# A change to a kernel

A Trainium2 kernel in Tile for eight cores. Each change is traced through the code before it is run; then its result is given, and at the end why.

## The inputs

From the reference program:

~~~python
kernel_name = 'mk_macaron_d1_jaxref_r4_0c7779'
~~~

The reference program's inputs, by name, type and shape, before any split over the cores:

~~~text
L0_attn_x: bfloat16 [4, 1024, 256]
L0_attn_W_dq: bfloat16 [256, 64]
L0_attn_W_uq: bfloat16 [64, 256]
L0_attn_W_dkv: bfloat16 [256, 64]
L0_attn_W_uk: bfloat16 [64, 256]
L0_attn_W_uv: bfloat16 [64, 256]
L0_attn_W_o: bfloat16 [256, 256]
L0_ffn_gate_weight: bfloat16 [8, 256]
L0_ffn_gate_up_proj: bfloat16 [8, 512, 256]
L0_ffn_down_proj: bfloat16 [8, 256, 256]
L0_ffn_similarity_matrix: bfloat16 [8, 8]
~~~

## The kernel

This version passes the check below.

~~~python
from collections import deque
import numpy as np
import concourse.bass as bass
from concourse import mybir
F16 = mybir.dt.float16
BF = mybir.dt.bfloat16
F32 = mybir.dt.float32
U32 = mybir.dt.uint32
ALU = mybir.AluOpType
ACT = mybir.ActivationFunctionType
AX = mybir.AxisListType
GROUPS = [list(range(8))]
BIG = 60000.0
def input_shard_spec():
    every = ("core_a", "core_b", "hbm")
    return {
        "L0_attn_x": (("core_a", "core_b"), None, None),
        "L0_ffn_gate_up_proj": (every, None, None),
        "L0_ffn_down_proj": (every, None, None),
    }
class K:
    pass
def load_consts(k):
    nc, cp = k.nc, k.cp
    g, d = k.ins["L0_ffn_gate_up_proj"], k.ins["L0_ffn_down_proj"]
    k.wg = k.wp.tile([128, 4, 256], BF, tag="wng", name="wg", bufs=4)
    nc.sync.dma_start(out=k.wg[:], in_=g[0].rearrange("(t p) h -> p t h", p=128))
    cst = np.zeros((128, 521), np.float16)
    cst[:, 0:128] = np.eye(128)
    cst[:, 256:264] = np.arange(8)
    cst[16::32, 264] = 1.0
    for q in range(64):
        cst[q, 265 + q : 521 : 64] = 1.0
    cc = cp.tile([128, 521], F16, name="cst")
    nc.scalar.dma_start(out=cc[:], in_=nc.inline_tensor(cst, name="c_cst")[:, :])
    pid = nc.partition_id()
    k.par = pid % 2
    k.bat = pid // 2
    x = k.ins["L0_attn_x"]
    k.x = cp.tile([128, 4, 256], BF, name="x")
    xv = x[0].rearrange("(t i p) d -> p i t d", t=4, i=128, p=2)
    nc.sync.dma_start(out=k.x[:, 0:2], in_=xv[bass.ds(k.par, 1), :, 0:2].squeeze(0))
    nc.scalar.dma_start(out=k.x[:, 2:4], in_=xv[bass.ds(k.par, 1), :, 2:4].squeeze(0))
    k.wd = k.wp.tile([128, 2, 256], BF, tag="wng", name="wd", bufs=4)
    k.mine = k.wp.tile([128, 3, 512], BF, tag="wng", name="mine", bufs=4)
    nc.sync.dma_start(out=k.wd[:], in_=d[0].rearrange("(t p) f -> p t f", p=128))
    k.id16 = cc[:, 0:128]
    k.sel = cc[:, 265:521]
    k.idb = cp.tile([128, 128], BF, name="idb")
    nc.vector.tensor_copy(k.idb[:], k.id16)
    k.mhalf = cp.tile([128, 4], F32, name="mhalf")
    nc.vector.memset(k.mhalf[:], -0.5)
    warm = cp.tile([128, 4], F32, name="warm")
    nc.scalar.activation(warm[:], k.mhalf[:], ACT.Silu)
    k.Vaug = cp.tile([128, 8, 16, 17], F16, name="Vaug")
    nc.vector.memset(k.Vaug[:, :, :, 16:17], 1.0)
    k.P = []
    for T in range(4):
        p = cp.tile([128, 8, 4, 128], F16, name=f"P{T}")
        nc.vector.memset(p[:, 0, :, 0:64], 0.0)
        k.P.append(p)
    k.KT = cp.tile([128, 4, 4, 1024], F16, name="KT")
    k.L = []
    for T in range(4):
        q = cp.tile([128, 128], F16, name=f"L{T}")
        nc.vector.memset(q[:], 0.0)
        k.L.append(q)
    k.Wuk = cp.tile([64, 16, 32], BF, name="Wukp")
    k.Wuq = cp.tile([128, 16, 32], BF, name="Wuqp")
    nc.vector.memset(k.Wuk[:], 0.0)
    nc.vector.memset(k.Wuq[:], 0.0)
    k.zero = cp.tile([128, 512], F16, name="zero")
    nc.vector.memset(k.zero[:], 0.0)
    gw = cp.tile([8, 256], BF, name="gw")
    nc.scalar.dma_start(out=gw[:], in_=k.ins["L0_ffn_gate_weight"][:, :])
    k.sim = cp.tile([8, 8], BF, name="sim")
    nc.sync.dma_start(out=k.sim[:], in_=k.ins["L0_ffn_similarity_matrix"][:, :])
    k.gw = gw
    k.wgT = [cp.tile([128, 8, 512], BF, name=f"wgT{i}") for i in range(2)]
    k.wdT = cp.tile([128, 8, 512], BF, name="wdT")
    k.cc = cc
    k.id32 = cp.tile([8, 8], F32, name="id32")
    nc.vector.tensor_copy(k.id32[:], k.id16[0:8, 0:8])
    k.iota8 = cp.tile([128, 8], F32, name="iota8")
    nc.vector.tensor_copy(k.iota8[:], cc[:, 256:264])
    k.kbias = cp.tile([128, 1], F32, name="kbias")
    nc.vector.tensor_copy(k.kbias[:], cc[:, 264:265])
    k.ones = cp.tile([128, 16], F16, name="ones")
    nc.vector.memset(k.ones[:], 1.0)
def gate_T(k):
    nc, cp = k.nc, k.cp
    mean = cp.tile([8, 1], F32, name="gmean")
    nc.vector.tensor_reduce(mean[:], k.gw[:], axis=AX.X, op=ALU.add)
    nc.vector.tensor_scalar(mean[:], mean[:], 1.0 / 256, None, ALU.mult)
    gc = cp.tile([8, 256], F32, name="gc")
    nc.vector.tensor_scalar(gc[:], k.gw[:], mean[:], None, ALU.subtract)
    gh = cp.tile([8, 2, 256], F16, name="gh")
    nc.vector.tensor_copy(gh[:, 0], gc[:])
    nc.vector.tensor_tensor(gh[:, 1], gc[:], gh[:, 0], ALU.subtract)
    k.gT = cp.tile([128, 2, 2, 8], F16, name="gT")
    gp = k.sm.tile([128, 2, 2, 8], F16, tag="sm", name="gp")
    for i in range(2):
        for hk in range(2):
            nc.tensor.transpose(gp[:, i, hk], gh[:, i, 128 * hk : 128 * hk + 128], k.id16[0:8, 0:8])
    nc.vector.tensor_copy(k.gT[:], gp[:])
def clear_keys(k):
    for T in range(4):
        for g in range(4):
            k.nc.gpsimd.memset(k.KT[:, T, g].bitcast(F32), 0.0)
def attn_consts(k):
    nc, cp = k.nc, k.cp
    m = np.zeros((2, 128, 640), np.float16)
    q, kk = np.arange(64)[:, None], np.arange(128)[None, :]
    for p in range(2):
        one = np.where(2 * (kk % 64) + kk // 64 > 2 * q + p, -BIG, 0.0).astype(np.float16)
        m[p, 0:64, 256:384] = one
        m[p, 0:64, 384:512] = -BIG
        m[p, 64:128, 384:512] = one
        m[p, :, 512:640] = np.tile(one, (2, 1))
    mk = cp.tile([128, 640], F16, name="mask")
    mt = nc.inline_tensor(m, name="c_mask")
    nc.sync.dma_start(out=mk[:], in_=mt[bass.ds(k.par, 1), :, :].squeeze(0))
    k.mrow = mk[:, 0:512]
    k.maskq = mk[:, 512:640]
    k.Wd = cp.tile([128, 2, 128], BF, name="Wdc")
    nc.gpsimd.dma_start(out=k.Wd[:, :, 0:64], in_=k.ins["L0_attn_W_dkv"].rearrange("(t p) c -> p t c", p=128))
    nc.gpsimd.dma_start(out=k.Wd[:, :, 64:128], in_=k.ins["L0_attn_W_dq"].rearrange("(t p) c -> p t c", p=128))
    wuk = cp.tile([64, 256], BF, name="wuk")
    wuq = cp.tile([128, 256], BF, name="wuq")
    k.wuv = cp.tile([64, 256], BF, name="wuv")
    nc.sync.dma_start(out=wuk[:], in_=k.ins["L0_attn_W_uk"][:, :])
    nc.sync.dma_start(out=wuq[64:128, :], in_=k.ins["L0_attn_W_uq"][:, :])
    nc.sync.dma_start(out=k.wuv[:], in_=k.ins["L0_attn_W_uv"][:, :])
    k.wo = cp.tile([128, 2, 256], BF, name="wo")
    nc.sync.dma_start(out=k.wo[:], in_=k.ins["L0_attn_W_o"].rearrange("(t p) c -> p t c", p=128))
    nc.gpsimd.tensor_copy(k.Wuk[:, :, 0:16], wuk.rearrange("p (h d) -> p h d", d=16))
    nc.gpsimd.tensor_scalar(
        k.Wuq[64:128, :, 0:16], wuq[64:128, :].rearrange("p (h d) -> p h d", d=16), 0.25, 1.0, ALU.mult, ALU.mult
    )
def send_weights(k, part):
    nc = k.nc
    pg = k.mm.tile([128, 2, 2, 128], BF, tag="mm", name="pg")
    for i in range(2):
        for j in range(2):
            src = k.wd[:, j] if part == 2 else k.wg[:, part + 2 * j]
            nc.tensor.transpose(pg[:, i, j], src[:, 128 * i : 128 * i + 128], k.idb[:])
    mine = k.mine[:, part]
    (nc.scalar.copy if part == 1 else nc.vector.tensor_copy)(mine, pg.rearrange("p i j q -> p (i j q)"))
    every = k.wdT if part == 2 else k.wgT[part]
    with k.tc.collective(replica_groups=GROUPS, shared_outs=[every[:]], sems=1) as cc:
        inc = cc.remote_dma_broadcast_einops(every[:], mine, remote_sem=cc.sems[0], repeat="R p f -> S p R f")
        cc.wait_inc(cc.sems[0], inc, acquire=[every[:]])
class LN:
    def __init__(self, k, src, ts):
        nc, wp = k.nc, k.wp
        self.k, n = k, len(ts)
        mv = wp.tile([128, 2, 2], F32, name="mv", bufs=2)
        for i, t in enumerate(ts):
            st = wp.tile([128, 6], F32, name="st", bufs=2)
            nc.vector.bn_stats(st[:], src[:, t])
            nc.vector.bn_aggr(mv[:, i], st[:])
        rs = self.rs = wp.tile([128, 2], F32, name="rs", bufs=2)
        ve = wp.tile([128, 2], F32, name="ve", bufs=2)
        nc.vector.tensor_scalar(ve[:, 0:n], mv[:, 0:n, 1], 1e-5, None, ALU.add)
        self.pow = nc.gpsimd.tensor_tensor(rs[:, 0:n], ve[:, 0:n], k.mhalf[:, 0:n], ALU.pow)
        self.xh = wp.tile([128, 2, 256], F16, name="xh", bufs=2)
        for i, t in enumerate(ts):
            nc.vector.tensor_scalar(
                self.xh[:, i], src[:, t], mv[:, i, 0:1], rs[:, i : i + 1], ALU.subtract, ALU.mult
            )
        self.n = n
    def high(self, copy=None, into=None):
        self.hi = transposed(self.k, self.xh[:, 0 : self.n], F16, "hT", copy, into)
        return self
def transposed(k, xh, dt, name, copy=None, into=None):
    nc, n = k.nc, xh.shape[1]
    pt = k.sm.tile([128, 2, 128 * n], dt, tag="sm", name="lnpt")
    if into is None:
        xT = k.wp.tile([128, 2, 256], dt, name=name, bufs=2)
        into = xT[:, :, 0 : 128 * n]
    for hk in range(2):
        for t in range(n):
            nc.tensor.transpose(
                pt[:, hk, 128 * t : 128 * t + 128],
                xh[:, t, 128 * hk : 128 * hk + 128],
                k.id16 if dt == F16 else k.idb[:],
            )
    (copy or nc.vector.tensor_copy)(into, pt[:])
    return into
class Route:
    def __init__(self, k, src, ts, W, oh):
        assert list(ts) == list(range(ts[0], ts[0] + len(ts)))
        self.k, self.src, self.n, self.W, self.oh = k, src, len(ts), W, oh
        self.sl = slice(ts[0], ts[0] + len(ts))
    def split(self, fast=False):
        k, nc, n = self.k, self.k.nc, self.n
        if self.src.dtype == BF:
            return
        x = self.src[:, self.sl]
        self.hl = k.wp.tile([128, 2, 2, 256], F16, name="hl", bufs=1)
        hi, lo = self.hl[:, 0, 0:n], self.hl[:, 1, 0:n]
        if fast:
            nc.scalar.copy(hi, x)
            nc.vector.tensor_tensor(lo, x, hi, ALU.subtract)
        else:
            nc.gpsimd.tensor_copy(hi, x)
            nc.gpsimd.tensor_tensor(lo, x, hi, ALU.subtract)
    def turn(self, copy=None):
        k = self.k
        if self.src.dtype == BF:
            self.xT = [transposed(k, self.src[:, self.sl], BF, "rT")]
        else:
            self.xT = [transposed(k, self.hl[:, i, 0 : self.n], F16, "rT", copy) for i in range(2)]
    def choose(self):
        k, nc, wp, n, oh = self.k, self.k.nc, self.k.wp, self.n, self.oh
        lg = k.sm.tile([128, n, 8], F32, tag="sm", name="lg")
        terms = [(x, i) for x in self.xT for i in range(2)]
        for t in range(n):
            i_mm = 0
            for xT, i in terms:
                for hk in range(2):
                    nc.tensor.matmul(
                        lg[:, t],
                        lhsT=xT[:, hk, 128 * t : 128 * t + 128],
                        rhs=k.gT[:, i, hk],
                        start=i_mm == 0,
                        stop=i_mm == 2 * len(terms) - 1,
                    )
                    i_mm += 1
        ls = wp.tile([128, n, 8], F32, name="ls", bufs=2)
        nc.vector.tensor_copy(ls[:], lg[:])
        mx = self.mx = wp.tile([128, n, 8], F32, name="mx8", bufs=2)
        ix = wp.tile([128, n, 8], U32, name="ix8", bufs=2)
        for t in range(n):
            nc.vector.max(mx[:, t], ls[:, t])
        for t in range(n):
            nc.vector.max_index(ix[:, t], mx[:, t], ls[:, t])
        ixf = self.ixf = wp.tile([128, n, 2], F32, name="ixf", bufs=2)
        nc.vector.tensor_copy(ixf[:], ix[:, :, 0:2])
        self.io = k.iota8.unsqueeze(1).to_broadcast([128, n, 8])
        nc.vector.tensor_tensor(
            oh[:, self.sl], self.io, ixf[:, :, 0:1].to_broadcast([128, n, 8]), ALU.is_equal
        )
    def weigh(self, rs, WT):
        k, nc, wp, n = self.k, self.k.nc, self.k.wp, self.n
        df = wp.tile([128, n], F32, name="df", bufs=2)
        nc.gpsimd.tensor_tensor(df[:], self.mx[:, :, 1], self.mx[:, :, 0], ALU.subtract)
        nc.gpsimd.tensor_tensor(df[:], df[:], rs[:, 0:n], ALU.mult)
        th = wp.tile([128, n], F32, name="rth", bufs=2)
        nc.scalar.activation(th[:], df[:], ACT.Tanh, scale=0.5)
        oh2 = wp.tile([128, n, 8], F32, name="oh2", bufs=2)
        nc.vector.tensor_tensor(oh2[:], self.io, self.ixf[:, :, 1:2].to_broadcast([128, n, 8]), ALU.is_equal)
        w12 = wp.tile([128, n, 2], F32, name="w12", bufs=2)
        nc.gpsimd.tensor_scalar(w12[:, :, 0], th[:], -1.0, 1.0, ALU.mult, ALU.add)
        nc.gpsimd.tensor_scalar(w12[:, :, 1], th[:], 1.0, None, ALU.add)
        dn = wp.tile([128, n], F32, name="dn", bufs=2)
        nc.gpsimd.tensor_tensor(dn[:], w12[:, :, 0], w12[:, :, 1], ALU.add)
        nc.gpsimd.tensor_scalar(dn[:], dn[:], 1e-12, None, ALU.max)
        nc.vector.reciprocal(dn[:], dn[:])
        nc.gpsimd.tensor_tensor(w12[:], w12[:], dn.unsqueeze(2).to_broadcast([128, n, 2]), ALU.mult)
        nc.gpsimd.tensor_tensor(oh2[:], oh2[:], w12[:, :, 1:2].to_broadcast([128, n, 8]), ALU.mult)
        wa = wp.tile([128, n, 8], F32, name="wa", bufs=2)
        nc.gpsimd.tensor_tensor(
            wa[:], self.oh[:, self.sl], w12[:, :, 0:1].to_broadcast([128, n, 8]), ALU.mult
        )
        self.end = nc.gpsimd.tensor_tensor(self.W[:, self.sl], wa[:], oh2[:], ALU.add)
        pw = k.sm.tile([8, n, 128], F16, tag="sm", name="pw")
        for t in range(n):
            nc.tensor.transpose(pw[:, t], self.W[:, self.sl.start + t], k.id16)
        nc.vector.tensor_copy(WT[:, 128 * self.sl.start : 128 * self.sl.stop], pw.rearrange("p t q -> p (t q)"))
def primary_exchange(k, oh, name):
    nc, wp = k.nc, k.wp
    pc = k.sm.tile([16, 4, 8], F32, tag="sm", name="pc")
    nc.tensor.matmul(pc[:], lhsT=k.ones[:], rhs=oh[:], start=True, stop=True)
    cnt = wp.tile([16, 8], F32, name=name + "cnt")
    nc.vector.tensor_reduce(cnt[:], pc.rearrange("p t e -> p e t"), axis=AX.X, op=ALU.add)
    allc = wp.tile([16, 8, 8], F32, name=name + "allc")
    with k.tc.collective(replica_groups=GROUPS, shared_outs=[allc[:]], sems=1) as cc:
        inc = cc.remote_dma_broadcast_einops(allc[:], cnt[:], remote_sem=cc.sems[0], repeat="R p f -> S p R f")
        cc.wait_inc(cc.sems[0], inc, acquire=[allc[:]])
    tot = wp.tile([8, 8], F32, name=name + "tot")
    nc.vector.tensor_reduce(tot[:], allc[0:8].rearrange("p r e -> p e r"), axis=AX.X, op=ALU.add)
    prim = wp.tile([8, 8], F32, name=name + "prim")
    nc.gpsimd.tensor_scalar(prim[:], tot[:], 0.5, None, ALU.is_gt)
    pen = wp.tile([8, 8], F32, name=name + "pen")
    nc.gpsimd.tensor_scalar(pen[:], prim[:], -1.0, 1e30, ALU.add, ALU.mult)
    sm = wp.tile([8, 8], F32, name=name + "sm")
    nc.gpsimd.tensor_tensor(sm[:], k.sim[:], prim[:], ALU.mult)
    nc.gpsimd.tensor_tensor(sm[:], sm[:], pen[:], ALU.add)
    bm = wp.tile([8, 8], F32, name=name + "bm")
    bi = wp.tile([8, 8], U32, name=name + "bi")
    nc.vector.max(bm[:], sm[:])
    nc.vector.max_index(bi[:], bm[:], sm[:])
    bj = wp.tile([8, 1], F32, name=name + "bj")
    nc.gpsimd.tensor_copy(bj[:], bi[:, 0:1])
    pself = wp.tile([8, 8], F32, name=name + "pself")
    nc.gpsimd.tensor_tensor(pself[:], prim[:], k.id32[:], ALU.mult)
    own = wp.tile([8, 1], F32, name=name + "own")
    nc.vector.tensor_reduce(own[:], pself[:], axis=AX.X, op=ALU.add)
    cond = wp.tile([8, 1], F32, name=name + "cond")
    nc.gpsimd.tensor_scalar(cond[:], bm[:, 0:1], 0.7, None, ALU.is_ge)
    nown = wp.tile([8, 1], F32, name=name + "nown")
    nc.gpsimd.tensor_scalar(nown[:], own[:], -1.0, -1.0, ALU.add, ALU.mult)
    nc.gpsimd.tensor_tensor(cond[:], cond[:], nown[:], ALU.mult)
    mj = wp.tile([8, 8], F32, name=name + "mj")
    nc.vector.scalar_tensor_tensor(mj[:], k.iota8[0:8, :], bj[:, 0:1], k.id32[:], ALU.is_equal, ALU.subtract)
    nc.vector.scalar_tensor_tensor(mj[:], mj[:], cond[:, 0:1], k.id32[:], ALU.mult, ALU.add)
    mb = wp.tile([8, 8], F16, name=name + "mb")
    nc.vector.tensor_scalar(mb[:], mj[:], 0.25, None, ALU.mult)
    return mb
def moe_gu(k, xT, hu, e, silu):
    nc, wp = k.nc, k.wp
    pool, tag = (k.ep, "e") if silu and e % 3 == 2 else (k.mm, "mm")
    p = [pool.tile([128, 512], F32, tag=tag, name=n) for n in ("g", "u")]
    for s in range(2):
        for fh in range(2):
            for hk in range(2):
                nc.tensor.matmul(
                    p[s][:, 256 * fh : 256 * fh + 256],
                    lhsT=k.wgT[fh][:, e, 256 * hk + 128 * s : 256 * hk + 128 * s + 128],
                    rhs=xT[:, hk, :],
                    start=hk == 0,
                    stop=hk == 1,
                )
    ho = hu[:, e].rearrange("p a b -> p (a b)")
    if silu == 2:
        sg = wp.tile([128, 2, 512], F16, tag="th", name="sgu", bufs=3)
        nc.scalar.activation(sg[:, 0], p[0][:], ACT.Silu)
        nc.scalar.activation(sg[:, 1], p[1][:], ACT.Copy, scale=2.0)
        nc.vector.tensor_tensor(ho, sg[:, 0], sg[:, 1], ALU.mult)
        return
    if silu:
        sg = wp.tile([128, 512], F32, name="th", bufs=3)
        nc.scalar.activation(sg[:], p[0][:], ACT.Silu)
        nc.vector.scalar_tensor_tensor(ho, sg[:], 2.0, p[1][:], ALU.mult, ALU.mult)
        return
    th = wp.tile([128, 512], F32, name="th", bufs=3)
    nc.scalar.activation(th[:], p[0][:], ACT.Tanh, scale=0.5)
    hg = wp.tile([128, 512], F32, name="hg", bufs=2)
    nc.vector.scalar_tensor_tensor(hg[:], th[:], 1.0, p[0][:], ALU.add, ALU.mult)
    nc.vector.tensor_tensor(ho, hg[:], p[1][:], ALU.mult)
def moe_gu_pair(k, xT, hu, e, fh):
    nc, wp = k.nc, k.wp
    pool, tag = (k.ep, "e") if e % 4 else (k.mm, "mm")
    p = [pool.tile([128, 2, 256], F32, tag=tag, name=n) for n in ("g", "u")]
    for s in range(2):
        for i in range(2):
            for hk in range(2):
                nc.tensor.matmul(
                    p[s][:, i],
                    lhsT=k.wgT[fh][:, e + i, 256 * hk + 128 * s : 256 * hk + 128 * s + 128],
                    rhs=xT[:, hk, :],
                    start=hk == 0,
                    stop=hk == 1,
                )
    sg = wp.tile([128, 2, 256], F32, tag="th", name="sg", bufs=3)
    nc.scalar.activation(sg[:], p[0][:], ACT.Silu)
    nc.vector.scalar_tensor_tensor(hu[:, e : e + 2, fh], sg[:], 2.0, p[1][:], ALU.mult, ALU.mult)
def moe_gu_half(k, xT, hu, e, i):
    nc, wp = k.nc, k.wp
    o = slice(128 * i, 128 * i + 128)
    p = k.mm.tile([128, 2, 256], F32, tag="mm", name="gu")
    for s in range(2):
        for fh in range(2):
            for hk in range(2):
                nc.tensor.matmul(
                    p[:, s, 128 * fh : 128 * fh + 128],
                    lhsT=k.wgT[fh][:, e, 256 * hk + 128 * s : 256 * hk + 128 * s + 128],
                    rhs=xT[:, hk, o],
                    start=hk == 0,
                    stop=hk == 1,
                )
    sg = wp.tile([128, 256], F32, tag="th", name="sg", bufs=3)
    nc.scalar.activation(sg[:], p[:, 0], ACT.Silu)
    nc.vector.scalar_tensor_tensor(
        hu[:, e, :, o],
        sg.rearrange("p (f t) -> p f t", f=2),
        2.0,
        p[:, 1].rearrange("p (f t) -> p f t", f=2),
        ALU.mult,
        ALU.mult,
    )
def moe_wb(k, mb, WT, c):
    nc, wp = k.nc, k.wp
    wb = wp.tile([128, 8, 256], F16, tag="wnd", name="wb", bufs=2)
    for q in (3, 0, 1, 2):
        pb = k.mm.tile([128, 2, 256], F32, tag="mm", name="pb")
        for i in range(2):
            nc.tensor.matmul(
                pb[:, i], lhsT=mb[:, 2 * q + i : 2 * q + i + 1].to_broadcast([8, 128]), rhs=WT[:, 256 * c : 256 * c + 256], start=True, stop=True
            )
        nc.scalar.copy(wb[:, 2 * q : 2 * q + 2], pb[:])
    return wb
def moe_hw(k, hu, wb, on_pool):
    nc, wp = k.nc, k.wp
    hw = [None] * 8
    for e in sorted(range(8), key=lambda e: e not in on_pool):
        hw[e] = wp.tile([128, 2, 256], F16, name=f"hw{e}", bufs=1)
        eng = nc.gpsimd if e in on_pool else nc.vector
        eng.tensor_tensor(hw[e][:], hu[:, e], wb[:, e].unsqueeze(1).to_broadcast([128, 2, 256]), ALU.mult)
    return hw
def moe_down(k, hw, i, out, res):
    nc = k.nc
    acc = k.sm.tile([128, 256], F32, tag="sm", name="acc")
    for e in range(8):
        for fk in range(2):
            nc.tensor.matmul(
                acc[:],
                lhsT=hw[e][:, fk, 128 * i : 128 * i + 128],
                rhs=k.wdT[:, e, 256 * fk : 256 * fk + 256],
                start=e == 0 and fk == 0,
                stop=e == 7 and fk == 1,
            )
        if e % 2:
            yield 0.5
    nc.vector.tensor_tensor(out, acc[:], res, ALU.add)
def project_c(k, ln, c, i, cT, copy):
    nc, n = k.nc, 128 * ln.n
    pc = k.sm.tile([128, 256], F32, tag="sm", name="pcT")
    for hk in range(2):
        nc.tensor.matmul(pc[:, 0:n], lhsT=k.Wd[:, hk], rhs=ln.hi[:, hk, :], start=hk == 0, stop=hk == 1)
    copy(cT[:, c, 128 * i : 128 * i + n], pc[:, 0:n])
def exchange_c(k, cT, c, crecv):
    with k.tc.collective(replica_groups=GROUPS, shared_outs=[crecv[:]], sems=1) as cc:
        inc = cc.remote_dma_broadcast_einops(
            crecv[:], cT[0:64, c], remote_sem=cc.sems[0], repeat="R p f -> S p R f"
        )
        cc.wait_inc(cc.sems[0], inc, acquire=[crecv[:]])
def build_kv(k, crecv, c):
    nc, wp = k.nc, k.wp
    kvx = wp.tile([64, 4, 2, 64], F16, name="kvx", bufs=2)
    rv = crecv.rearrange("p (b r) f -> p b r f", r=2)[:, bass.ds(k.bat, 1)].squeeze(1)
    nc.gpsimd.tensor_copy(
        kvx.rearrange("p j r t -> p r j t"), rv.rearrange("p r (j t) -> p r j t", t=64)
    )
    kf = kvx.rearrange("p j r t -> p (j r t)")
    kd = crecv.rearrange("p (b r) (j t) -> p b j r t", r=2, t=64)[:, bass.ds(k.bat, 1)].squeeze(1)
    kn = wp.tile([128, 4, 512], F16, tag="wng", name="kn", bufs=4)
    for T in range(4):
        pk = k.mm.tile([128, 512], F32, tag="mm", name="pk")
        nc.tensor.matmul(
            pk[:], lhsT=k.Wuk[:, 4 * T : 4 * T + 4].rearrange("p h d -> p (h d)"), rhs=kd, start=True, stop=True
        )
        if T > 1 and c == 0:
            nc.vector.tensor_scalar(kn[:, T], pk[:], k.kbias[:], None, ALU.add)
        else:
            nc.scalar.activation(kn[:, T], pk[:], ACT.Identity, bias=k.kbias[:])
        if T < 2 and c == 0:
            for g in range(4):
                r = slice(32 * g, 32 * g + 32)
                nc.vector.tensor_copy(k.KT[r, T, g, 0:512], kn[r, T])
        if T == 3:
            for g in range(4):
                r = slice(32 * g, 32 * g + 32)
                o = 0 if c else 2
                nc.sync.dma_start(out=k.KT[r, o:4, g, 512 * c : 512 * c + 512], in_=kn[r, o:4])
    yield
    for q in range(2):
        pv = k.mm.tile([128, 2, 256], F32, tag="mm", name="pv")
        for i in range(2):
            o = 256 * q + 128 * i
            nc.tensor.matmul(pv[:, i], lhsT=kf[:, o : o + 128], rhs=k.wuv[:], start=True, stop=True)
        i = 4 * c + 2 * q
        nc.scalar.copy(k.Vaug[:, i : i + 2, :, 0:16], pv.rearrange("p i (h d) -> p i h d", d=16))
def project_q(k, cT, J, Ts, stop):
    nc = k.nc
    c, o, n = J // 2, 128 * (J % 2), len(Ts)
    pq = k.mm.tile([128, n, 128], F32, tag="mm", name="pq")
    for x, T in enumerate(Ts):
        nc.tensor.matmul(
            pq[:, x],
            lhsT=k.Wuq[64:128, 4 * T : 4 * T + 4].rearrange("p h d -> p (h d)"),
            rhs=cT[64:128, c, o : o + 128],
            start=x == 0,
            stop=stop and x == n - 1,
            skip_group_check=True,
        )
    return pq
def queries(k, cT, J):
    pq = project_q(k, cT, J, range(4), True)
    Q = k.wp.tile([128, 4, 128], F16, name="Q1", bufs=2)
    k.nc.scalar.copy(Q[:], pq[:])
    return Q
def queries_max(k, cT, J, Ts):
    nc, n = k.nc, len(Ts)
    pq = project_q(k, cT, J, Ts, False)
    for x, T in enumerate(Ts):
        nc.tensor.matmul(pq[:, x], lhsT=k.L[T][:], rhs=k.id16, start=False, stop=x == n - 1, skip_group_check=True)
    Q = k.wp.tile([128, 2, 128], F16, name="Q2", bufs=2)
    nc.scalar.copy(Q[:, 0:n], pq[:])
    return Q
def row_max(k, Q, J, Ts):
    nc, wp = k.nc, k.wp
    n = (2 * J + 2) * 128
    for T in Ts:
        for g in range(4):
            mt = wp.tile([128, 1], F32, name="mt", bufs=4)
            for s in range(0, n, 512):
                w = min(512, n - s)
                whole = s + w == n
                ps = k.mm.tile([128, 512], F32, tag="mm", name="p1")
                nc.tensor.matmul(ps[:, 0:w], lhsT=Q[:, T], rhs=k.KT[:, T, g, s : s + w], start=True, stop=True)
                junk = wp.tile([128, 512], F16, name="junk", bufs=2)
                nc.vector.tensor_tensor_reduce(
                    out=junk[:, 0:w],
                    in0=ps[:, 0:w],
                    in1=k.mrow[:, 512 - w : 512] if whole else k.zero[:, 0:w],
                    scale=-1.0,
                    scalar=mt[:] if s else 3.0e38,
                    op0=ALU.add,
                    op1=ALU.min,
                    accum_out=k.L[T][:, 32 * g + 16 : 32 * g + 17] if whole else mt[:],
                )
                yield
def scores_exp(k, Q2, J, Ts):
    nc = k.nc
    for x, T in enumerate(Ts):
        for b in range(2 * J + 2):
            i = 2 * J + 1 - b
            lo = 64 if b == 0 else 0
            ps = k.ep.tile([128, 4, 128], F32, tag="e", name="p2")
            for g in range(4):
                nc.tensor.matmul(
                    ps[:, g, lo:128],
                    lhsT=k.KT[:, T, g, 128 * i : 128 * i + 128],
                    rhs=Q2[:, x, lo:128],
                    start=g == 0,
                    stop=b > 1 and g == 3,
                    skip_group_check=True,
                )
            if b < 2:
                nc.tensor.matmul(
                    ps[:, :, lo : lo + 64],
                    lhsT=k.maskq,
                    rhs=k.sel.rearrange("p (g n) -> p g n", g=4),
                    start=False,
                    stop=True,
                    skip_group_check=True,
                )
            nc.scalar.activation(k.P[T][:, b, :, lo:128], ps[:, :, lo:128], ACT.Exp)
            yield
def attn_out(k, J, Ts, at, aT, fast):
    nc, wp, n = k.nc, k.wp, len(Ts)
    av = k.sm.tile([128, 4 * n, 17], F32, tag="sm", name="av")
    for x, T in enumerate(Ts):
        for g in range(4):
            for b in range(2 * J + 2):
                nc.tensor.matmul(
                    av[:, 4 * x + g],
                    lhsT=k.P[T][:, b, g],
                    rhs=k.Vaug[:, 2 * J + 1 - b, 4 * T + g],
                    start=(x == 0 and g == 0 and b == 0),
                    stop=b == 2 * J + 1,
                    skip_group_check=True,
                )
    rc = wp.tile([128, 8, 1], F32, name="rc", bufs=2)
    nc.vector.reciprocal(rc[:, 0 : 4 * n], av[:, :, 16:17])
    nc.vector.tensor_tensor(
        at[:, Ts[0] : Ts[0] + n].rearrange("p t (g d) -> p (t g) d", d=16),
        av[:, :, 0:16],
        rc[:, 0 : 4 * n].to_broadcast([128, 4 * n, 16]),
        ALU.mult,
    )
    yield 0.6
    if Ts[-1] % 2:
        Tp = Ts[-1] // 2
        pt = k.sm.tile([128, 128], F16, tag="sm", name="atp")
        nc.tensor.transpose(pt[:], at[:, 2 * Tp : 2 * Tp + 2].rearrange("p t d -> p (t d)"), k.id16)
        (nc.vector.tensor_copy if fast else nc.scalar.copy)(aT[:, Tp], pt[:])
        yield 0.6
    if Ts[-1] == 3:
        po = k.sm.tile([128, 256], F32, tag="sm", name="po")
        for kt in range(2):
            nc.tensor.matmul(po[:], lhsT=aT[:, kt], rhs=k.wo[:, kt], start=kt == 0, stop=kt == 1)
        nc.vector.tensor_tensor(k.x2[:, J], po[:], k.x1[:, J], ALU.add)
        yield 0.6
def attention(k, cT, Q0, before, after, fill):
    order = (0, 1, 3, 2)
    stages = [(J, (2 * Tp, 2 * Tp + 1)) for J in order for Tp in range(2)]
    stages[-1:] = [(order[-1], (2,)), (order[-1], (3,))]
    ev = []
    def at(t, f):
        ev.append((t, len(ev), f))
    Q1, O, aT = {0: Q0}, {}, {}
    fifo = deque(fill)
    gens = {}
    def feed():
        try:
            return next(fifo[0])
        except StopIteration:
            fifo.popleft()
            return 0.0
    def adv(key):
        return lambda: next(gens[key])
    def ready(J):
        if J in before:
            need, f = before[J]
            while need():
                feed()
            return f
        return lambda: None
    def start(J, Ts):
        i = order.index(J)
        if Ts[0] == 2 and i + 1 < 4:
            ready(order[i + 1])()
            Q1[order[i + 1]] = queries(k, cT, order[i + 1])
        gens[("m", J, Ts)] = row_max(k, Q1[J], J, Ts)
    def start_exp(J, Ts):
        gens[("e", J, Ts)] = scores_exp(k, queries_max(k, cT, J, Ts), J, Ts)
    def out(J, Ts):
        if Ts[0] == 0:
            aT[J] = k.wp.tile([128, 2, 128], F16, name="aT", bufs=2)
            O[J] = k.wp.tile([128, 4, 64], F16, name="at", bufs=2)
        fast = (J, Ts) == stages[-1]
        g = attn_out(k, J, Ts, O[J], aT[J], fast)
        if fast:
            with k.tc.high_priority(2000):
                for _ in g:
                    pass
        else:
            next(g)
            fifo.append(g)
        if Ts[-1] == 3:
            fifo.extend(after.get(J, ()))
    t = 0.0
    ends = []
    for J, Ts in stages:
        at(t, lambda J=J, Ts=Ts: start(J, Ts))
        n = (2 * J + 2) * 128
        for _ in range(4 * len(Ts)):
            for s in range(0, n, 512):
                at(t + 0.001, adv(("m", J, Ts)))
                t += min(512, n - s) / 960 + 0.08
        ends.append(t)
    e = 0.0
    for s, (J, Ts) in enumerate(stages):
        n = (2 * J + 2) * len(Ts)
        e = max(e, ends[s] + 1.2)
        d = max(0.5, (ends[s + 1] - e) / n if s + 1 < len(stages) else 0.0)
        at(ends[s] + 0.5, lambda J=J, Ts=Ts: start_exp(J, Ts))
        for i in range(n):
            at(e + d * i, adv(("e", J, Ts)))
        e += d * n
        at(e + 0.5, lambda J=J, Ts=Ts: out(J, Ts))
    clock = 0.0
    for t, _, f in sorted(ev, key=lambda e: e[:2]):
        f()
        while fifo and clock <= t:
            clock = max(clock, t - 1.0) + feed()
    for g in list(fifo):
        for _ in g:
            pass
def store(k, ots, ts):
    nc, tc = k.nc, k.tc
    evs = [k.wp.tile([128, 8, 256], BF, tag="wng", name="ev", bufs=4) for _ in ts]
    with tc.collective(replica_groups=GROUPS, shared_outs=[ev[:] for ev in evs], sems=1) as cc:
        inc = 0
        for ev, ot in zip(evs, ots):
            inc += cc.remote_dma_broadcast_einops(ev[:], ot[:], remote_sem=cc.sems[0], repeat="R p f -> S p R f")
        cc.wait_inc(cc.sems[0], inc, acquire=[ev[:] for ev in evs])
    for ev, t in zip(evs, ts):
        eng = nc.sync if t % 2 == 0 else nc.scalar
        eng.dma_start(
            out=k.outs[0].rearrange("b (t i p) d -> t i b p d", t=4, i=128, p=2)[t],
            in_=ev.rearrange("i (b p) d -> i b p d", p=2),
        )
def kernel(tc, ins, outs):
    nc = tc.nc
    k = K()
    k.tc, k.nc, k.ins, k.outs = tc, nc, ins, outs
    PS = bass.MemoryType.PSUM
    with (
        tc.block(name="body", schedule_with_timeline_sim=True),
        tc.tile_pool(name="cp", bufs=1) as cp,
        tc.tile_pool(name="wp", bufs=1) as wp,
        tc.tile_pool(name="mmp", bufs=4, space=PS) as mm,
        tc.tile_pool(name="exp", bufs=2, space=PS) as ep,
        tc.tile_pool(name="smp", bufs=2, space=PS) as sm,
    ):
        k.cp, k.wp, k.mm, k.ep, k.sm = cp, wp, mm, ep, sm
        load_consts(k)
        k.x1 = cp.tile([128, 4, 256], F32, name="x1")
        k.x2 = cp.tile([128, 4, 256], F32, name="x2")
        cT = cp.tile([128, 2, 256], F16, name="cT")
        hu = [cp.tile([128, 8, 2, 256], F16, name=f"hu{c}") for c in range(2)]
        def router(n):
            oh = wp.tile([128, 4, 8], F16, name="onehot" + n)
            W = wp.tile([128, 4, 8], F16, name="W" + n)
            WT = wp.tile([8, 512], F16, name="WT" + n)
            return oh, W, WT
        oh, W, WT = router("1")
        for i in range(2):
            send_weights(k, i)
        ln = [LN(k, k.x, (0, 1)).high()]
        gate_T(k)
        rt = [Route(k, k.x, (2 * c, 2 * c + 1), W, oh) for c in range(2)]
        for r in rt:
            r.turn()
        for r in rt:
            r.choose()
        mb = primary_exchange(k, oh, "m")
        send_weights(k, 2)
        ln.append(LN(k, k.x, (2, 3)).high())
        for i in range(8):
            if i in (1, 2):
                rt[i - 1].weigh(ln[i - 1].rs, WT)
            moe_gu_pair(k, ln[0].hi, hu[0], 2 * (i % 4), i // 4)
        with tc.issue_after(rt[1].end.ins):
            attn_consts(k)
        def mid_steps(c):
            wb = moe_wb(k, mb, WT, c)
            yield 1.5
            hw = moe_hw(k, hu[c], wb, (0, 1, 6, 7) if c else (6, 7))
            yield 1.0
            yield 1.0
            for i in range(2):
                yield from moe_down(k, hw, i, k.x1[:, 2 * c + i], k.x[:, 2 * c + i])
                yield 0.4
            if c == 0:
                hT = wp.tile([128, 2, 256], F16, name="hT", bufs=2)
                for i in range(2):
                    la = LN(k, k.x1, (i,))
                    la.high(None, hT[:, :, 128 * i : 128 * i + 128])
                    project_c(k, la, c, i, cT, nc.vector.tensor_copy)
                crecv = cp.tile([64, 8, 256], F16, name=f"crecv{c}")
                exchange_c(k, cT, c, crecv)
                cr.append(crecv)
                return
            la = LN(k, k.x1, (2 * c, 2 * c + 1))
            yield 1.2
            yield 0.6
            la.high(nc.scalar.copy)
            yield 0.6
            project_c(k, la, c, 0, cT, nc.scalar.copy)
            crecv = cp.tile([64, 8, 256], F16, name=f"crecv{c}")
            exchange_c(k, cT, c, crecv)
            cr.append(crecv)
            yield 0.6
        cr = []
        for _ in mid_steps(0):
            pass
        with tc.issue_after(rt[1].end.ins):
            clear_keys(k)
        for e in range(8):
            if e == 6:
                Q0 = queries(k, cT, 0)
            moe_gu(k, ln[1].hi, hu[1], e, 2 if e < 4 else 1)
        kv = build_kv(k, cr[0], 0)
        next(kv)
        m1 = mid_steps(1)
        for _ in range(2):
            next(m1)
        list(kv)
        oh2, W2, WT2 = router("2")
        halves = [(0, 1), (2, 3)]
        h2 = [cp.tile([128, 2, 256], F16, name=f"h2{c}") for c in range(2)]
        def head2(ts):
            r = Route(k, k.x2, ts, W2, oh2)
            l = LN(k, k.x2, ts)
            r.split()
            yield 0.6
            yield 0.6
            o = 128 * (ts[0] % 2)
            l.high(nc.scalar.copy, h2[ts[0] // 2][:, :, o : o + 128 * len(ts)])
            yield 0.6
            yield 0.6
            r.turn(nc.scalar.copy)
            yield 0.6
            yield 0.6
            r.choose()
            yield 0.6
            yield 0.6
            yield 0.6
            yield 0.6
            r.weigh(l.rs, WT2)
            yield 0.6
        def gu_half(i):
            for e in range(8):
                moe_gu_half(k, h2[1], hu[1], e, i)
                yield 1.0
        def gu(c, es, silu):
            for e in es:
                moe_gu(k, h2[c][:], hu[c], e, silu)
                yield 2.0
        attention(
            k,
            cT,
            Q0,
            {3: (lambda: len(cr) < 2, lambda: list(build_kv(k, cr[1], 1)))},
            {1: [head2((0, 1))], 3: [head2((3,))], 2: [gu(0, range(5), False), gu(0, range(5, 8), True), gu_half(1)]},
            [m1],
        )
        with tc.high_priority(2000):
            r = Route(k, k.x2, (2,), W2, oh2)
            r.split(True)
            r.turn()
            r.choose()
            l = LN(k, k.x2, (2,))
            mb = primary_exchange(k, oh2, "m")
            l.high(None, h2[1][:, :, 0:128])
            r.weigh(l.rs, WT2)
        for _ in gu_half(0):
            pass
        for c in range(2):
            wb = moe_wb(k, mb, WT2, c)
            hw = moe_hw(k, hu[c], wb, (7,))
            ots = []
            for i, t in enumerate(halves[c]):
                ot = wp.tile([128, 256], BF, name="ot", bufs=4)
                list(moe_down(k, hw, i, ot[:], k.x2[:, t]))
                ots.append(ot)
                if c:
                    store(k, [ot], [t])
            if c == 0:
                store(k, ots, halves[c])
~~~

## The check

Each version is built for the chip and then run in the instruction-level simulator with its race detector on. The run must end, and the outputs must be finite and agree with the reference within bounds. A version can fail by a data race, a semaphore race, a deadlock, NaN or inf, wrong values, a read of memory that it has not written, or a refusal by the build. The simulator fills memory that was never written with NaN and refuses most reads of bytes that still belong to an earlier tile. Tile gives a tile its slot at its first write; tiles of one tag take their slots in the order in which the code first writes them, while other ready work may be reordered; a deadlock over slots is found when the kernel is built.

## Change 1, to the kernel above

~~~diff
--- before.py
+++ after.py
@@ -586,7 +586,7 @@
     gens = {}
     def feed():
         try:
-            return next(fifo[0])
+            return next(fifo[0]) or 0.0
         except StopIteration:
             fifo.popleft()
             return 0.0
@@ -602,7 +602,8 @@
     def start(J, Ts):
         i = order.index(J)
         if Ts[0] == 2 and i + 1 < 4:
-            ready(order[i + 1])()
+            if order[i + 1] not in before:
+                pass
             Q1[order[i + 1]] = queries(k, cT, order[i + 1])
         gens[("m", J, Ts)] = row_max(k, Q1[J], J, Ts)
     def start_exp(J, Ts):
@@ -626,6 +627,9 @@
     ends = []
     for J, Ts in stages:
         at(t, lambda J=J, Ts=Ts: start(J, Ts))
+        i = order.index(J)
+        if Ts[0] == 2 and i < 3 and order[i + 1] in before:
+            at(t + 0.6 * 8 * (J + 1) / 2 - 3.0, lambda J=order[i + 1]: ready(J)())
         n = (2 * J + 2) * 128
         for _ in range(4 * len(Ts)):
             for s in range(0, n, 512):
@@ -707,50 +711,72 @@
             moe_gu_pair(k, ln[0].hi, hu[0], 2 * (i % 4), i // 4)
         with tc.issue_after(rt[1].end.ins):
             attn_consts(k)
-        def mid_steps(c):
-            wb = moe_wb(k, mb, WT, c)
-            yield 1.5
-            hw = moe_hw(k, hu[c], wb, (0, 1, 6, 7) if c else (6, 7))
-            yield 1.0
-            yield 1.0
-            for i in range(2):
-                yield from moe_down(k, hw, i, k.x1[:, 2 * c + i], k.x[:, 2 * c + i])
-                yield 0.4
-            if c == 0:
-                hT = wp.tile([128, 2, 256], F16, name="hT", bufs=2)
-                for i in range(2):
-                    la = LN(k, k.x1, (i,))
-                    la.high(None, hT[:, :, 128 * i : 128 * i + 128])
-                    project_c(k, la, c, i, cT, nc.vector.tensor_copy)
-                crecv = cp.tile([64, 8, 256], F16, name=f"crecv{c}")
-                exchange_c(k, cT, c, crecv)
-                cr.append(crecv)
-                return
-            la = LN(k, k.x1, (2 * c, 2 * c + 1))
-            yield 1.2
-            yield 0.6
-            la.high(nc.scalar.copy)
-            yield 0.6
-            project_c(k, la, c, 0, cT, nc.scalar.copy)
+        cr = []
+        def exchanged(c):
             crecv = cp.tile([64, 8, 256], F16, name=f"crecv{c}")
             exchange_c(k, cT, c, crecv)
             cr.append(crecv)
-            yield 0.6
-        cr = []
-        for _ in mid_steps(0):
-            pass
+        wb = [moe_wb(k, mb, WT, 0)]
+        hw = moe_hw(k, hu[0], wb[0], (6, 7))
+        wb.append(moe_wb(k, mb, WT, 1))
+        for i in range(2):
+            list(moe_down(k, hw, i, k.x1[:, i], k.x[:, i]))
+        hT = wp.tile([128, 2, 256], F16, name="hT", bufs=2)
+        for i in range(2):
+            la = LN(k, k.x1, (i,))
+            la.high(None, hT[:, :, 128 * i : 128 * i + 128])
+            project_c(k, la, 0, i, cT, nc.vector.tensor_copy)
+        exchanged(0)
         with tc.issue_after(rt[1].end.ins):
             clear_keys(k)
-        for e in range(8):
-            if e == 6:
-                Q0 = queries(k, cT, 0)
-            moe_gu(k, ln[1].hi, hu[1], e, 2 if e < 4 else 1)
+        def second():
+            hw = [None] * 8
+            def weighted(e):
+                moe_gu(k, ln[1].hi, hu[1], e, 2 if e < 4 else 1)
+                hw[e] = wp.tile([128, 2, 256], F16, name=f"hw{e}", bufs=1)
+                nc.vector.tensor_tensor(
+                    hw[e][:], hu[1][:, e], wb[1][:, e].unsqueeze(1).to_broadcast([128, 2, 256]), ALU.mult
+                )
+            for e in range(6):
+                weighted(e)
+            acc = [k.sm.tile([128, 256], F32, tag="sm", name="acc") for _ in range(2)]
+            def down(e):
+                for i in range(2):
+                    for fk in range(2):
+                        nc.tensor.matmul(
+                            acc[i][:],
+                            lhsT=hw[e][:, fk, 128 * i : 128 * i + 128],
+                            rhs=k.wdT[:, e, 256 * fk : 256 * fk + 256],
+                            start=e == 0 and fk == 0,
+                            stop=e == 7 and fk == 1,
+                        )
+            for e in range(4):
+                down(e)
+            yield
+            weighted(6)
+            yield 1.5
+            down(4)
+            down(5)
+            yield 1.0
+            weighted(7)
+            yield 1.5
+            down(6)
+            down(7)
+            for i in range(2):
+                nc.vector.tensor_tensor(k.x1[:, 2 + i], acc[i][:], k.x[:, 2 + i], ALU.add)
+            yield 1.5
+            la = LN(k, k.x1, (2, 3))
+            yield 1.2
+            la.high(nc.scalar.copy)
+            yield 0.6
+            project_c(k, la, 1, 0, cT, nc.scalar.copy)
+            exchanged(1)
+            yield 0.6
+        m1 = second()
+        next(m1)
+        Q0 = queries(k, cT, 0)
         kv = build_kv(k, cr[0], 0)
         next(kv)
-        m1 = mid_steps(1)
-        for _ in range(2):
-            next(m1)
-        list(kv)
         oh2, W2, WT2 = router("2")
         halves = [(0, 1), (2, 3)]
         h2 = [cp.tile([128, 2, 256], F16, name=f"h2{c}") for c in range(2)]
@@ -788,7 +814,7 @@
             Q0,
             {3: (lambda: len(cr) < 2, lambda: list(build_kv(k, cr[1], 1)))},
             {1: [head2((0, 1))], 3: [head2((3,))], 2: [gu(0, range(5), False), gu(0, range(5, 8), True), gu_half(1)]},
-            [m1],
+            [m1, kv],
         )
         with tc.high_priority(2000):
             r = Route(k, k.x2, (2,), W2, oh2)
~~~

### Trace

1. The diff, hunk by hunk.
 - `feed()`: `return next(fifo[0]) or 0.0` turns a bare `yield` into 0.0.
 - `start`: the call `ready(order[i + 1])()` is removed before `queries`, which reads `cT`.
 - Event list: a `ready` event is added for chunk 1's K/V, touching `KT`, `Vaug[:, 4:8]`, `crecv1`.
 - `mid_steps` is replaced by straight code for chunk 0 and by `second()` for chunk 1: both `wb` tiles (tag "wnd", bufs=2), `hw0..hw7` (bufs=1), two `acc` tiles (PSUM tag "sm", bufs=2), `x1[:, 2:4]`, `cT[:, 1]`, `crecv1`.
 - `Q0 = queries(k, cT, 0)` moves behind `next(m1)`. `list(kv)` is removed.
 - `attention` is given `[m1, kv]`, so the tail of `build_kv` (the writer of `Vaug[:, 0:4, :, 0:16]`) runs from the fifo.

2. `feed`. The tail of `build_kv` has no further yield, so `next(kv)` runs it and ends in StopIteration, giving 0.0. The first `yield` of `second()` is consumed by `next(m1)` outside `feed`. Later yields are numbers. No None reaches `clock`.

3. Tag "wnd". `wb` is 8·256·2 = 4096 bytes, with two slots. The writes come in order wb[0], wb[1], and only `moe_wb` uses the tag. Both fit, and the final two calls wait on readers long since issued. `WT` for columns 256:512 is written by `rt[1].weigh` in the pair loop, before `moe_wb(..., 1)`. Closed.

4. Tag `hw{e}`, bufs=1. Chunk 1's `hw0` is written after `list(moe_down(...))` of both i has been issued, so the earlier tile's readers precede it in code. Trips e=0, e=5 and e=7 each take their own name. No cycle arises.

5. Tag "sm", two PSUM slots. Both `acc` tiles take them at `down(0)`. Does any other "sm" tile get its first write before the adds? `queries` and `build_kv` use "mm"; `row_max` uses "mm"; `scores_exp` uses "e". The first later "sm" writers are `lnpt` in `la.high` and `av` in `attn_out`. `lnpt` follows the adds in `second()`. The position of `av` needs the clock, computed below. Each `acc` owns a whole bank, since PSUM tiles are padded to one bank, so the two interleaved groups with `start=e == 0 and fk == 0` do not clear one another's written bits; the Trainium skill's PSUM page confines the clearing to one bank and its written quadrants.

6. The event times. For J=0, n=256, so each row-max trip costs 256/960+0.08 = 0.347; eight trips give ends[0] = 2.773 and ends[1] = 5.547. For J=1, n=512, a trip costs 0.613, so ends[2] = 10.453 and ends[3] = 15.36. J=3 has two pieces per g, so ends[4] = 25.17.
 Stage 0 exp: n = 2·2 = 4, e = 2.773+1.2 = 3.973, d = max(0.5, (5.547−3.973)/4 = 0.393) = 0.5, so e becomes 5.973. Hence `out(0, (0, 1))` is at 6.473.

7. The fifo clock, under `while fifo and clock <= t: clock = max(clock, t - 1.0) + feed()`.
 - t=0: `start` runs, then `weighted(6)` is fed; clock 1.5.
 - first event at or after 1.5: `down(4)`, `down(5)`; clock 2.5.
 - at or after 2.5: `weighted(7)`; clock 4.0.
 - at or after 4.0: `down(6)`, `down(7)` and the two adds; clock 5.5.
 - at 5.547: `LN`; clock 6.7.
 - at or after 6.7: `la.high`; clock 7.3.
 - at or after 7.3: `project_c`, `exchanged(1)`; clock 7.9.
 - at or after 7.9: m1 ends with 0.0, then `kv` runs its tail.
 Events are spaced at most about 0.6 here, so `t - 1.0` does not overtake the clock. The adds thus precede `av`, which closes the question left in step 5.

8. The removed `ready` before `queries`. `start(1, (2, 3))` at 10.453 calls `queries(k, cT, 3)`, reading `cT[64:128, 1, 128:256]`. `project_c(k, la, 1, 0, ...)` writes all 256 columns of `cT[:, 1]` at the feed near t=7.3, which is earlier in code. The new `ready(3)` event lies at 10.453+0.6·8·2/2−3.0 = 12.253, before `start(3, (0, 1))` at 15.36, so `KT[..., 512:1024]` is written before J=3's row max. Closed.

9. The removed `list(kv)`. Who writes `Vaug` columns 0:16 for blocks 0 to 3 before the first read? The only writer is `nc.scalar.copy(k.Vaug[:, i : i + 2, :, 0:16], ...)` after `build_kv`'s `yield`. `next(kv)` stops at that yield, so `KT` is filled, and `Vaug` holds only the ones from `memset(k.Vaug[:, :, :, 16:17], 1.0)`.
 The first reader is `attn_out` for J=0, Ts=(0, 1), run at once by `next(g)` inside `out`: `rhs=k.Vaug[:, 2 * J + 1 - b, 4 * T + g]`, blocks 1 and 0, heads 0 to 7, all 17 columns. It is emitted at event 6.473.
 By step 7 the clock is then 6.7, with `la.high` and `project_c` still ahead of `kv`. The tail of `kv` is emitted only once an event reaches 7.9. Could `ready` drain the fifo sooner? Its event is at 12.253, and `out` does not call it.
 So the matmul is written before the copy that should feed it.

10. Could scheduling rescue this? Tile derives its dependencies from trace order. A read traced first makes the later copy a write-after-read, so the copy is held behind the matmul on every schedule. `Vaug` is in pool cp with bufs=1, with no earlier tile under that name. Columns 0:16 of blocks 0 and 1 are unwritten when J=0's first `av` matmul reads them. Its 8·2 = 16 matmuls each take 16 unwritten columns out of 17. J=0's second stage is out at 10.953, after the tail, and its own `Vaug` reads are unaffected.

11. Weighing. The slot, bank and `cT` questions close. The `Vaug` read before its write follows from fixed Python event times, so it is certain on every schedule. The bytes would carry the simulator's NaN into `av`, `at` and onward, but the first event is the unwritten read itself. The forecast is a failure as a read of never-written memory, with NaN as its consequence should it be reported by value.

Verdict before the run: it reads memory that it has not written, or goes out of bounds (chance of passing: 4 in 100).

### Result

The version read memory that it had not written, or went out of bounds.

~~~text
concourse.bass_interp.WorkerFailure: Worker process crashed during simulation: 1 (exit code 1), 2 (exit code 1), 3 (exit code 1), 4 (exit code 1), 5 (exit code 1), 6 (exit code 1), 7 (exit code 1), 8 (exit code 1)
Worker 1 raised RuntimeError: Attempt to read data for sbuf tensor Vaug_133 (id: 14) accessed memory that's partially uninitialized
(The other workers' errors are in this exception's `raised`, and on stderr.)
~~~

## Trying a fix

Step 9 found it: the partially unwritten Vaug_133 is Vaug, read by J=0's first av matmuls before build_kv's tail, queued last by `[m1, kv],`, fills columns 0:16. A repair must put that tail ahead of `out(0, (0, 1))`; queueing kv first keeps the fifo hand-over.

~~~diff
--- before.py
+++ after.py
@@ -815,5 +815,5 @@
             {3: (lambda: len(cr) < 2, lambda: list(build_kv(k, cr[1], 1)))},
             {1: [head2((0, 1))], 3: [head2((3,))], 2: [gu(0, range(5), False), gu(0, range(5, 8), True), gu_half(1)]},
-            [m1, kv],
+            [kv, m1],
         )
         with tc.high_priority(2000):
~~~

The first feed at t=0 runs the whole tail and returns 0.0, so blocks 0 to 3 are written before the event at 6.473, and the clock still gives 1.5 after weighted(6). The two pv tiles come before that expert's mm tiles and end in scalar copies; both acc banks stay apart. Every m1 time is unchanged, so cT and cr stay ready. What remains is a slot or race fault further on that the unwritten read hid. Chance of passing: 88 in 100.

The patched version passed the check.

The run confirms that tracing the tail at t=0 is early enough and that no later slot or race fault was hidden; the patched version was not run on a chip. The patch cures the fault and keeps `kv` in the fifo. It gives up the place of the two `pv` tiles behind the feeds of `m1`, since they now come before `weighted(6)`. Draining `kv` before `attention`, as the version before change 1 does, would by the same order also mend it.

## Why change 1 failed

The rule that decides is the program order of first write and first read, taken from the code: Tile derives dependencies from traced accesses, so a copy traced later can only be held behind the read. Before the change `list(kv)` traced both copies ahead of `attention`. A chip would be harmed too (not run): the matmuls would take leftover SBUF bytes as values, and J=0's attention for heads 0 to 7 would be wrong.

The trace in hindsight. The forecast was right. Step 9 decided it, on the clock of steps 6 and 7, which recounts: 2.773 + 1.2 = 3.973, four scores at 0.5 give 5.973, out at 6.473; the feeds give 1.5, 2.5, 4.0, 5.5, 6.7, 7.3, 7.9. Step 10's 8·2 = 16 matmuls and the second stage's 10.953 also hold. The word "partially" in the message fits step 9's one written column of 17. Step 11's doubt, whether NaN would be reported by value, is settled: the read itself was refused. The passing run of the patched version, which keeps the `wb`, `acc` and moved `ready` code, agrees with steps 3, 5 and 8 in the simulator.

To carry over. When a generator that was drained is instead stepped once and queued, list the writes after its yield and compute from the scheduling clock whether they are traced before the first reader of those bytes.
